# A change to a kernel

A Trainium2 kernel in raw Bass. Each change is traced through the code before it is run; then its result is given, and at the end why.

## The reference

~~~python
import numpy as np
import jax
import jax.numpy as jnp
def _softmax(x, axis=-1):
    return jax.nn.softmax(x, axis=axis)
def _gelu(x):
    return jax.nn.gelu(x, approximate=True)
def _silu(x):
    return jax.nn.silu(x)
def _sigmoid(x):
    return jax.nn.sigmoid(x)
def _layernorm(x, axis=-1, eps=1e-05):
    m = jnp.mean(x, axis=axis, keepdims=True)
    v = jnp.var(x, axis=axis, keepdims=True)
    return (x - m) / jnp.sqrt(v + eps)
def _scatter_add(tgt, idx, src, axis=0):
    return tgt.at[idx].add(src)
def _segment_sum(src, seg, n):
    return jax.ops.segment_sum(src, seg, n)
kernel_name = 'mk_adj_preln_d1_adj_r2_d9f50c'
def setup_inputs(seed: int=0):
    np.random.seed(seed)
    _w = jnp.asarray
    def _rec_inputs():
        import jax
        import jax.numpy as jnp
        _gk = jax.random.key(seed)
        x = -0.000929 + 1 * jax.random.normal(jax.random.fold_in(_gk, 1), (8192, 64), jnp.float32)
        _a = jax.random.bernoulli(jax.random.fold_in(_gk, 2), 0.000488281, (8192, 8192))
        _a = jnp.logical_or(_a, jnp.swapaxes(_a, -1, -2))
        _a = jnp.logical_or(_a, jnp.eye(8192, dtype=bool))
        _af = _a.astype(jnp.float32)
        adj = _af
        return (x, adj)
    x, adj = _rec_inputs()
    def _L0_gnn_setup():
        import jax, jax.numpy as jnp
        import numpy as np
        N = 8192
        D_IN = 64
        D_OUT = 64
        EDGE_P = 0.002
        key = jax.random.key(seed)
        kx, ka, kw = jax.random.split(key, 3)
        X = jax.random.normal(kx, (N, D_IN), dtype=jnp.float32)
        adj = (jax.random.uniform(ka, (N, N)) < EDGE_P).astype(jnp.float32)
        W = jax.random.normal(kw, (D_OUT, 2 * D_IN), dtype=jnp.float32) * (1.0 / np.sqrt(2 * D_IN))
        return {'X': X, 'adj': adj, 'W': W}
    _L0_gnn_all = _L0_gnn_setup()
    _L0_gnn_in = {k: v for k, v in _L0_gnn_all.items() if k in ('W',)}
    del _L0_gnn_all
    return {'x': x, 'adj': adj, 'L0_gnn_W': _L0_gnn_in['W']}
def reference(x, adj, L0_gnn_W):
    import jax
    import jax.numpy as jnp
    def _L0_gnn_ref(X, adj, W):
        import jax, jax.numpy as jnp
        import numpy as np
        N = 8192
        D_IN = 64
        D_OUT = 64
        EDGE_P = 0.002
        deg = jnp.sum(adj, axis=1, keepdims=True)
        nb_agg = adj @ X / jnp.maximum(deg, 1.0)
        X_cat = jnp.concatenate([X, nb_agg], axis=1)
        out = X_cat @ W.T
        return jax.nn.relu(out)
    h = jnp.maximum(_layernorm(x, axis=-1), 0.0)
    x = x + _L0_gnn_ref(h, adj, L0_gnn_W)
    return x
_drawn_inputs = setup_inputs
def setup_inputs(seed=0):
    import zlib
    import numpy as np
    out = dict(_drawn_inputs(seed))
    spreads = {}
    factors = {}
    for name, (base, spread) in spreads.items():
        noise = np.random.default_rng([zlib.crc32(name.encode()), seed]).standard_normal(out[name].shape)
        drawn = base * np.exp(spread * noise) if base else spread * noise
        out[name] = jnp.asarray(drawn.astype(out[name].dtype))
    for name, factor in factors.items():
        out[name] = (out[name] * factor).astype(out[name].dtype)
    return out
~~~

## The kernel

This version passes the check below. Lines that stand in the diff are not repeated here, as marked.

~~~python
import concourse.bass as bass
from concourse import mybir
from contextlib import ExitStack
def gnn_layer(nc: bass.Bass, x: bass.AP, adj: bass.AP, adj_parts: bass.AP, w: bass.AP, out: bass.AP):
    F32 = mybir.dt.float32
    ALU = mybir.AluOpType
    ACT = mybir.ActivationFunctionType
    AX = mybir.AxisListType
    P = 128
    D = w.shape[1]
    NT = x.shape[1] // D
    RING = adj.shape[1]
    PIECE = adj.shape[3]
    NG, _, C = out.shape
    PARTS = adj_parts.shape[0]
    PC = C // PARTS
    S = 4
    SLOTS = RING // S
    CHUNK = S * PIECE
    NP = adj.shape[0] * RING // (NG - 1)
    NCH = NP // S
    TP = NT // NP
# ... lines 23 to 28 stand in the diff
    BPC = CW // C
    MPB = C // P
# ... lines 31 to 42 stand in the diff
            return ctx.enter_context(nc.sbuf_tensor(name, shape, F32))
        def bank(name):
            return ctx.enter_context(nc.psum_tensor(name, [P, C], F32))
        def sem(name):
            return ctx.enter_context(nc.semaphore(name))
        ring = sb("ring", [P, RING * PIECE])
# ... lines 49 to 59 stand in the diff
        w2 = sb("w2", [P, P])
        neg_mean = sb("neg_mean", [P, NT])
        var = sb("var", [P, NT])
        std = sb("std", [P, NT])
        rstd = sb("rstd", [P, NT])
# ... lines 65 to 88 stand in the diff
        var_ready = sem("var_ready")
        std_ready = sem("std_ready")
        h_ready = sem("h_ready")
        x_transposed = sem("x_transposed")
# ... lines 93 to 108 stand in the diff
        def piece(j):
            return ring[:, j * PIECE:(j + 1) * PIECE]
        def slot(k):
            return ring[:, k % SLOTS * CHUNK:(k % SLOTS + 1) * CHUNK]
        def of_slot(k):
# ... lines 114 to 134 stand in the diff
                sp.dma_start(slot(k), src).then_inc(slot_landed[k % SLOTS], 16)
# ... lines 136 to 145 stand in the diff
                    sp.wait_ge(pieces_used, WHOLE + (m + 1) * S)
                    sp.wait_ge(pieces_added, WHOLE + (m + 1) * S)
                sp.dma_start(ring[:, at:at + width],
                             last_chunks[1, m][:, at % CHUNK:at % CHUNK + width]).then_inc(tail_landed[i], 16)
        @block.gpsimd
        def _(pool):
            nc.gpsimd.memset(w1[:, :], 0.0).then_inc(acc_read, 1)
# ... lines 153 to 161 stand in the diff
            act.wait_ge(w_zeroed, 1)
            for half in range(2):
                q = slice(half * D, (half + 1) * D)
                act.dma_start(w1[q, q], w[0:D, :]).then_inc(w_landed, 16)
                act.dma_start(w2[q, q], w[D:2 * D, :]).then_inc(w_landed, 16)
            def square(c):
                act.wait_ge(centred, c + 1)
                if c >= 2:
                    act.wait_ge(var_ready, c - 1)
                nc.scalar.activation(sq[:, c % 2 * CW:(c % 2 + 1) * CW], xh[:, c * CW:(c + 1) * CW],
                                     ACT.Square).then_inc(squared, 1)
            def root_of_var(c):
                act.wait_ge(var_ready, c + 1)
                nc.scalar.activation(std[:, c * CT:(c + 1) * CT], var[:, c * CT:(c + 1) * CT],
                                     ACT.Sqrt).then_inc(std_ready, 1)
            def copy_out(c, filled, banks, dst, done):
                for b in range(BPC):
                    act.wait_ge(filled, c * BPC + b + 1)
                    at = c * CW + b * C
# ... lines 181 to 186 stand in the diff
                copy_out(c, projected, p_mm, proj, proj_ready)
            x_out(0)
            square(0)
            x_out(1)
            square(1)
            root_of_var(0)
# ... lines 193 to 228 stand in the diff
        def _(dve):
            chain = [0]
            def step(ins):
                chain[0] += 1
                ins.then_inc(ln_chain, 1)
                dve.wait_ge(ln_chain, chain[0])
            def view(t, c):
                return t[:, c * CW:(c + 1) * CW].rearrange("p (t f) -> p t f", f=D)
            def over_features(t, c):
                return t[:, c * CT:(c + 1) * CT].unsqueeze(2).to_broadcast([P, CT, D])
            def centre(c):
                dve.wait_ge(x_landed[c], 16)
                m = neg_mean[:, c * CT:(c + 1) * CT]
                step(nc.vector.tensor_reduce(m, view(xh, c), AX.X, ALU.add))
                step(nc.vector.tensor_scalar(m, m, -1.0 / D, None, ALU.mult))
                dve.wait_ge(x_transposed, (c + 1) * BPC)
                nc.vector.tensor_tensor(view(xh, c), view(xh, c), over_features(neg_mean, c),
                                        ALU.add).then_inc(centred, 1)
            def variance(c):
                dve.wait_ge(squared, c + 1)
                v = var[:, c * CT:(c + 1) * CT]
                s = sq[:, c % 2 * CW:(c % 2 + 1) * CW].rearrange("p (t f) -> p t f", f=D)
                step(nc.vector.tensor_reduce(v, s, AX.X, ALU.add))
                nc.vector.tensor_scalar(v, v, 1.0 / D, EPS, ALU.mult, ALU.add).then_inc(var_ready, 1)
            def normalise(c):
                dve.wait_ge(std_ready, c + 1)
                q = slice(c * CT, (c + 1) * CT)
                step(nc.vector.reciprocal(rstd[:, q], std[:, q]))
                step(nc.vector.tensor_tensor(corr[:, q], var[:, q], rstd[:, q], ALU.mult))
                step(nc.vector.tensor_tensor(corr[:, q], corr[:, q], rstd[:, q], ALU.mult))
                step(nc.vector.tensor_scalar(corr[:, q], corr[:, q], -0.5, 1.5, ALU.mult, ALU.add))
                step(nc.vector.tensor_tensor(rstd[:, q], rstd[:, q], corr[:, q], ALU.mult))
                nc.vector.scalar_tensor_tensor(view(xh, c), view(xh, c), 0.0, over_features(rstd, c),
                                               ALU.max, ALU.mult).then_inc(h_ready, 1)
            centre(0)
            centre(1)
            variance(0)
            centre(2)
            normalise(0)
            variance(1)
            centre(3)
            normalise(1)
            variance(2)
            normalise(2)
            variance(3)
            normalise(3)
            def accumulate(to, so_far, js, before, past=0):
                for i, j in enumerate(js):
                    fresh = so_far is not acc and so_far is not lead
                    if not fresh:
                        dve.wait_ge(pieces_added, before)
# ... lines 280 to 310 stand in the diff
                dve.wait_ge(finish_chain, n * STEPS + 4)
                nc.vector.scalar_tensor_tensor(here, tmp, 0.0, here, ALU.max, ALU.add).then_inc(finished, 1)
            open_group(0, 0)
# ... lines 314 to 372 stand in the diff
            def transposes(c, src, banks, done):
                for b in range(BPC):
                    for i in range(MPB):
# ... lines 376 to 405 stand in the diff
                    pe.wait_ge(x_t_ready, (c - 1) * BPC)
                transposes(c, xh, x_banks[c % 2], x_transposed)
            for c in range(CH):
                pe.wait_ge(h_ready, c + 1)
# ... lines 410 to 498 stand in the diff
    from concourse import mybir
    from concourse.bass_utils import run_bass_kernel_spmd
    n, d = x.shape
    rows, halves, pairs, ring, pieces, parts = 128, 2, 4, 16, 32, 2
    tiles = n // rows
    groups = tiles // (halves * pairs)
    a = np.asarray(adj).reshape(rows, groups, pairs, halves, rows, tiles)
    whole = a[:, :-1].reshape(rows, groups - 1, pairs, halves, rows, pieces, tiles // pieces)
    last = a[:, -1].reshape(rows, parts, pairs // parts, halves, rows, ring, tiles // ring)
    arrays = {
        "x": np.ascontiguousarray(np.asarray(x).reshape(rows, tiles * d)),
        "adj": np.ascontiguousarray(whole.transpose(1, 5, 4, 6, 3, 2, 0)).reshape(
            (groups - 1) * pieces // ring, ring, rows, -1),
        "adj_parts": np.ascontiguousarray(last.transpose(1, 5, 4, 6, 3, 2, 0)).reshape(parts, ring, rows, -1),
        "w": np.ascontiguousarray(np.asarray(L0_gnn_W).T),
    }
    nc = bacc.Bacc("TRN2", target_bir_lowering=False, num_devices=1)
    aps = {k: nc.dram_tensor(k, v.shape, mybir.dt.from_np(v.dtype), kind="ExternalInput").ap()
           for k, v in arrays.items()}
    out = nc.dram_tensor("out", (groups, halves * d, pairs * rows), mybir.dt.float32, kind="ExternalOutput").ap()
    gnn_layer(nc, aps["x"], aps["adj"], aps["adj_parts"], aps["w"], out)
    r = run_bass_kernel_spmd(nc, [arrays], core_ids=[0])
    y = r.results[0]["out"].reshape(groups, halves, d, pairs, rows)
    return np.ascontiguousarray(y.transpose(4, 0, 3, 1, 2)).reshape(n, d)
~~~

## The check

Each version is built for the chip and then run in the instruction-level simulator with its race detector on. The run must end, and the outputs must be finite and agree with the reference within bounds. A version can fail by a data race, a semaphore race, a deadlock, NaN or inf, wrong values, a read of memory that it has not written, or a refusal by the build. The simulator fills memory that was never written with NaN and refuses most reads of bytes that still belong to an earlier tile.

## Change 1, to the kernel above

~~~diff
--- before.py
+++ after.py
@@ -23,6 +23,7 @@
     TL = NT // RING
     LEAD = 2
     DIRECT = 4
+    PART_DIRECT = 2
     CH = 4
     CT = NT // CH
     CW = CT * D
@@ -31,12 +32,15 @@
     EPS = 1e-5
     STEPS = 4
     LAST = NG - 1
+    Q4 = P // S
     def by_group(a):
-        a = a.rearrange("(g r) (j s) p c -> g (r j) (s p c)", r=NP // RING, s=S)
-        return a.rearrange("g j (q e) -> g j q e", q=P)
+        a = a.rearrange("(g r) (j a v) p c -> g (r j) v a (p c)", r=NP // RING, a=S, v=TL // TP)
+        return a.rearrange("g j v a (b e) -> g j v a b e", b=Q4)
     chunks = by_group(adj)
     chunks_ahead = by_group(adj[NP // RING:])
-    last_chunks = adj_parts.rearrange("r (j s) p c -> r j (s p c)", s=S).rearrange("r j (q e) -> r j q e", q=P)
+    last_chunks = adj_parts.rearrange("r (j a) p c -> r j (a p c)", a=S).rearrange("r j (q e) -> r j q e", q=P)
+    def chunk(of, g, k):
+        return of[g, k // 2, k % 2]
     ctx = ExitStack()
     with ctx:
         def sb(name, shape):
@@ -49,11 +53,14 @@
         acc = sb("acc", [P, PIECE])
         lead = sb("lead", [P, PIECE])
         proj = sb("proj", [P, NT * D])
-        proj_more = sb("proj_more", [P, NT * D // 2])
         h_t = sb("h_t", [P, NT * D])
         x_t = sb("x_t", [P, NT * D])
         agg_sb = sb("agg_sb", [P, C])
         tmp_sb = sb("tmp_sb", [P, C])
+        quarters_sb = sb("quarters_sb", [P, C])
+        pick = sb("pick", [P, P + D])
+        pair = sb("pair", [P, D])
+        hp_more = sb("hp_more", [P, C])
         ident = sb("ident", [P, P])
         ones = sb("ones", [P, D])
         w1 = sb("w1", [P, P])
@@ -65,24 +72,25 @@
         corr = sb("corr", [P, NT])
         xh = proj
         sq = acc
-        HALF = NT * D // 2
-        def proj_last(tile):
-            at = tile * D
-            return x_t[:, at:at + D] if at < HALF else proj_more[:, at - HALF:at - HALF + D]
         agg = bank("agg")
         deg = bank("deg")
         x_tr = [bank(f"x_tr{i}") for i in range(BPC)]
         h_tr = [bank(f"h_tr{i}") for i in range(BPC)]
         p_mm = [bank(f"p_mm{i}") for i in range(BPC)]
         x_banks = [x_tr, [agg, deg]]
-        p2_banks = [h_tr, p_mm]
         root = x_tr[0]
+        quarters = x_tr[1]
+        Q = P // 4
+        joined = h_tr[0]
+        hp = [[agg_sb, tmp_sb], [quarters_sb, hp_more]]
         x_landed = [sem(f"x_landed{c}") for c in range(CH)]
         w_landed = sem("w_landed")
         slot_landed = [sem(f"slot_landed{s}") for s in range(SLOTS)]
         w_zeroed = sem("w_zeroed")
         ident_zeroed = sem("ident_zeroed")
         consts_ready = sem("consts_ready")
+        pick_zeroed = sem("pick_zeroed")
+        pair_made = sem("pair_made")
         ln_chain = sem("ln_chain")
         centred = sem("centred")
         squared = sem("squared")
@@ -93,16 +101,18 @@
         h_transposed = sem("h_transposed")
         projected = sem("projected")
         x_t_ready = sem("x_t_ready")
+        hp_ready = sem("hp_ready")
         h_t_ready = sem("h_t_ready")
         proj_ready = sem("proj_ready")
-        projected_last = sem("projected_last")
-        proj_last_ready = sem("proj_last_ready")
         pieces_used = sem("pieces_used")
         pieces_added = sem("pieces_added")
         acc_read = sem("acc_read")
         finished = sem("finished")
+        quarters_read = sem("quarters_read")
+        deg_ready = sem("deg_ready")
         root_ready = sem("root_ready")
         agg_read = sem("agg_read")
+        joined_ready = sem("joined_ready")
         finish_chain = sem("finish_chain")
         out_stored = sem("out_stored")
         block = ctx.enter_context(nc.Block())
@@ -114,21 +124,22 @@
             return range(k % SLOTS * S, k % SLOTS * S + S)
         def landed(g, k):
             return g * (16 * NCH // SLOTS) + 16 * (k // SLOTS + 1)
-        TAIL = ([(2 * i * PIECE, 2 * PIECE) for i in range(4)] + [(i * PIECE, PIECE) for i in range(8, RING - 1)]
-                + [((RING - 1) * PIECE, PIECE // 2), ((RING - 1) * PIECE + PIECE // 2, PIECE // 4),
-                   ((RING - 1) * PIECE + 3 * PIECE // 4, PIECE // 4)])
+        HALF, QUARTER = PIECE // 2, PIECE // 4
+        TAIL = ([(2 * i * PIECE, 2 * PIECE) for i in range(4)] + [(i * PIECE, PIECE) for i in range(8, RING - 2)]
+                + [((RING - 2) * PIECE + i * HALF, HALF) for i in range(3)]
+                + [((RING - 1) * PIECE + i * QUARTER, QUARTER) for i in range(2, 4)])
         tail_landed = [sem(f"tail_landed{i}") for i in range(len(TAIL))]
-        PART_DIRECT = (11, 12)
-        TAIL_DIRECT = (7, 8)
-        CLOSED = RING - 4
+        TAIL_DIRECT = (6, 7)
+        CLOSED = 8
         WHOLE = LAST * NP
-        FOLDED = WHOLE + RING + CLOSED + 7
+        FOLDS = 2 * (RING - CLOSED) - 2
+        FOLDED = WHOLE + RING + CLOSED + FOLDS + 1
         @block.sync
         def _(sp):
             for c in range(CH):
                 sp.dma_start(xh[:, c * CW:(c + 1) * CW], x[:, c * CW:(c + 1) * CW]).then_inc(x_landed[c], 16)
             for k in range(SLOTS):
-                sp.dma_start(slot(k), chunks[0, k]).then_inc(slot_landed[k], 16)
+                sp.dma_start(slot(k), chunk(chunks, 0, k)).then_inc(slot_landed[k], 16)
             def reload(g, k, src):
                 sp.wait_ge(pieces_used, g * NP + (k + 1) * S)
                 sp.wait_ge(pieces_added, g * NP + (k + 1) * S)
@@ -136,10 +147,10 @@
             with sp.Fori(0, LAST - 1) as g:
                 for k in range(NCH):
                     ahead = k + SLOTS
-                    reload(g, k, chunks[g, ahead] if ahead < NCH else chunks_ahead[g, ahead - NCH])
+                    reload(g, k, chunk(chunks, g, ahead) if ahead < NCH else chunk(chunks_ahead, g, ahead - NCH))
             for k in range(NCH):
                 ahead = k + SLOTS
-                reload(LAST - 1, k, chunks[LAST - 1, ahead] if ahead < NCH else last_chunks[0, ahead - NCH])
+                reload(LAST - 1, k, chunk(chunks, LAST - 1, ahead) if ahead < NCH else last_chunks[0, ahead - NCH])
             for i, (at, width) in enumerate(TAIL):
                 m = at // CHUNK
                 if at % CHUNK == 0:
@@ -153,9 +164,23 @@
             nc.gpsimd.memset(w2[:, :], 0.0).then_inc(w_zeroed, 1)
             nc.gpsimd.memset(ones[:, :], 1.0).then_inc(finished, 1)
             nc.gpsimd.memset(ident[:, :], 0.0).then_inc(ident_zeroed, 1)
+            nc.gpsimd.memset(pick[:, :], 0.0).then_inc(pick_zeroed, 1)
+            nc.gpsimd.memset(pair[:, :], 0.0).then_inc(pair_made, 1)
             pool.wait_ge(ident_zeroed, 1)
             nc.gpsimd.affine_select(out=ident[:, :], in_=ident[:, :], compare_op=ALU.not_equal, fill=1.0, base=0,
                                     pattern=[[-1, P]], channel_multiplier=1).then_inc(consts_ready, 1)
+            pool.wait_ge(pick_zeroed, 1)
+            for i in range(4):
+                pool.wait_ge(consts_ready, 2 * i + 1)
+                nc.gpsimd.memset(pick[i * Q:i * Q + 1, i // 2 * D:(i // 2 + 1) * D], 1.0).then_inc(consts_ready, 1)
+                pool.wait_ge(consts_ready, 2 * i + 2)
+                nc.gpsimd.memset(pick[i * Q:i * Q + 1, P:P + D], 1.0).then_inc(consts_ready, 1)
+            for i in range(2):
+                pool.wait_ge(pair_made, i + 1)
+                if i == 0:
+                    pool.wait_ge(consts_ready, 9)
+                nc.gpsimd.affine_select(out=pair[:, :], in_=pair[:, :], compare_op=ALU.not_equal, fill=1.0,
+                                        base=-i * D, pattern=[[-1, D]], channel_multiplier=1).then_inc(pair_made, 1)
         @block.scalar
         def _(act):
             act.wait_ge(acc_read, 1)
@@ -181,6 +206,15 @@
                     nc.scalar.copy(dst[:, at:at + C], banks[b][:, :]).then_inc(done, 1)
             def x_out(c):
                 copy_out(c, x_transposed, x_banks[c % 2], x_t, x_t_ready)
+            def hp_out(c):
+                if c >= 2:
+                    act.wait_ge(projected, (c - 1) * BPC)
+                for b in range(BPC):
+                    act.wait_ge(h_transposed, c * BPC + b + 1)
+                    for v in range(2):
+                        src = h_tr[b][:, :].rearrange("f (a v b s) -> f v a b s", a=2, v=2, s=S)[:, v]
+                        dst = hp[c % 2][v][:, :].rearrange("f (s a b) -> f a b s", s=S, a=S)[:, 2 * b:2 * b + 2]
+                        nc.scalar.copy(dst, src).then_inc(hp_ready, 1)
             def h_out(c):
                 copy_out(c, h_transposed, h_tr, h_t, h_t_ready)
             def p_out(c):
@@ -193,36 +227,44 @@
             square(2)
             x_out(2)
             root_of_var(1)
+            hp_out(0)
             h_out(0)
             p_out(0)
             x_out(3)
             square(3)
             root_of_var(2)
+            hp_out(1)
             h_out(1)
             p_out(1)
             root_of_var(3)
+            hp_out(2)
             h_out(2)
             p_out(2)
+            hp_out(3)
             h_out(3)
             p_out(3)
-            def copy_aggregate(used, n, width):
+            def copy_aggregate(used):
                 act.wait_ge(pieces_used, used)
-                nc.scalar.copy(agg_sb[:, 0:width], agg[:, 0:width]).then_inc(agg_read, 1)
-                act.wait_ge(finished, n + 2)
+                nc.scalar.copy(agg_sb[:, :], agg[:, :]).then_inc(agg_read, 1)
+            def copy_quarters(n):
+                act.wait_ge(acc_read, n + 2)
+                nc.scalar.copy(quarters_sb[:, :], quarters[:, :]).then_inc(quarters_read, 1)
             with act.Fori(0, LAST - 1) as g:
-                copy_aggregate(g * NP + NP, g, C)
+                copy_aggregate(g * NP + NP)
+                copy_quarters(g)
+                act.wait_ge(finished, g + 2)
                 act.dma_start(out[g], x_t[:, bass.ts(g, C)]).then_inc(out_stored, 16)
-            act.wait_ge(out_stored, 16 * (LAST - 1))
-            for f in range(CH * BPC):
-                act.wait_ge(projected_last, f + 1)
-                at = f * C
-                dst = x_t[:, at:at + C] if at < HALF else proj_more[:, at - HALF:at - HALF + C]
-                nc.scalar.copy(dst, p2_banks[f // 2 % 2][f % 2][:, :]).then_inc(proj_last_ready, 1)
-            copy_aggregate(WHOLE, LAST - 1, C)
+            copy_aggregate(WHOLE)
+            copy_quarters(LAST - 1)
+            act.wait_ge(finished, LAST + 1)
             act.dma_start(out[LAST - 1], x_t[:, (LAST - 1) * C:LAST * C]).then_inc(out_stored, 16)
-            copy_aggregate(WHOLE + RING, LAST, PC)
+            copy_aggregate(WHOLE + RING)
+            copy_quarters(LAST)
+            act.wait_ge(finished, LAST + 2)
             act.dma_start(out[LAST][:, 0:PC], x_t[:, LAST * C:LAST * C + PC]).then_inc(out_stored, 16)
-            copy_aggregate(WHOLE + 2 * RING, LAST + 1, PC)
+            copy_quarters(LAST + 1)
+            copy_aggregate(WHOLE + 2 * RING)
+            act.wait_ge(finished, LAST + 3)
             act.dma_start(out[LAST][:, PC:C], x_t[:, LAST * C + PC:NG * C]).then_inc(out_stored, 16)
             act.wait_ge(out_stored, 16 * (LAST + PARTS))
         @block.vector
@@ -280,31 +322,32 @@
                     grown = 1 + fresh + (past if i == len(js) - 1 else 0)
                     nc.vector.tensor_tensor(to[:, :], so_far[:, :], piece(j), ALU.add).then_inc(pieces_added, grown)
                     before, so_far = before + grown, to
-            def open_group(g, before):
-                for k in range(LEAD):
+            def open_group(g, before, chunks_led=LEAD):
+                for k in range(chunks_led):
                     dve.wait_ge(slot_landed[k % SLOTS], landed(g, k))
                     if k == 0:
                         accumulate(lead, piece(0), of_slot(0)[1:], before)
                     else:
                         accumulate(lead, lead, of_slot(k), before + k * S)
-            def rest_of_group(g, before):
-                for k in range(LEAD, NCH):
-                    if k == DIRECT:
+            def rest_of_group(g, before, first=LEAD, end=NCH, direct=DIRECT):
+                for k in range(first, end):
+                    if k == direct:
                         continue
                     dve.wait_ge(slot_landed[k % SLOTS], landed(g, k))
-                    if k == LEAD:
+                    if k == first:
                         dve.wait_ge(acc_read, g + 1)
-                    accumulate(acc, lead if k == LEAD else acc, of_slot(k), before + k * S,
-                               past=S if k == DIRECT - 1 else 0)
-            def finish(n, width, columns):
+                    accumulate(acc, lead if k == first else acc, of_slot(k), before + k * S,
+                               past=S if k + 1 == direct else 0)
+            def finish(n, columns, aggregated, ready):
+                width = columns.stop - columns.start if isinstance(columns, slice) else C
                 tmp, here = tmp_sb[:, 0:width], x_t[:, columns]
-                dve.wait_ge(acc_read, n + 2)
+                dve.wait_ge(deg_ready, n + 1)
                 nc.vector.tensor_scalar(tmp, deg[:, 0:width], 1.0, None, ALU.max).then_inc(finish_chain, 1)
                 dve.wait_ge(finish_chain, n * STEPS + 1)
                 nc.vector.reciprocal(tmp, tmp).then_inc(finish_chain, 1)
                 dve.wait_ge(finish_chain, n * STEPS + 2)
-                dve.wait_ge(agg_read, n + 1)
-                nc.vector.tensor_tensor(tmp, agg_sb[:, 0:width], tmp, ALU.mult).then_inc(finish_chain, 1)
+                dve.wait_ge(*ready)
+                nc.vector.tensor_tensor(tmp, aggregated[:, 0:width], tmp, ALU.mult).then_inc(finish_chain, 1)
                 dve.wait_ge(finish_chain, n * STEPS + 3)
                 dve.wait_ge(root_ready, n + 1)
                 nc.vector.tensor_tensor(tmp, tmp, root[:, 0:width], ALU.add).then_inc(finish_chain, 1)
@@ -314,59 +357,45 @@
             with dve.Fori(0, LAST - 1) as g:
                 rest_of_group(g, g * NP)
                 open_group(g + 1, g * NP + NP)
-                finish(g, C, bass.ts(g, C))
+                finish(g, bass.ts(g, C), agg_sb, (agg_read, g + 1))
             rest_of_group(LAST - 1, (LAST - 1) * NP)
-            open_group(LAST, WHOLE)
-            finish(LAST - 1, C, slice((LAST - 1) * C, LAST * C))
-            done, so_far = WHOLE + LEAD * S, lead
-            for m in range(LEAD, SLOTS):
-                dve.wait_ge(slot_landed[m], landed(LAST, m))
-                if m == LEAD:
-                    dve.wait_ge(acc_read, LAST + 1)
-                for j in of_slot(m):
-                    if j in PART_DIRECT:
-                        continue
-                    past = len(PART_DIRECT) if j + 1 == PART_DIRECT[0] else 0
-                    accumulate(acc, so_far, [j], done, past)
-                    done, so_far = done + 1 + past, acc
+            open_group(LAST, WHOLE, 1)
+            finish(LAST - 1, slice((LAST - 1) * C, LAST * C), agg_sb, (agg_read, LAST))
+            rest_of_group(LAST, WHOLE, first=1, end=SLOTS, direct=PART_DIRECT)
+            done = WHOLE + RING
             dve.wait_ge(tail_landed[0], 16)
             accumulate(lead, piece(0), [1], done)
             dve.wait_ge(tail_landed[1], 16)
             accumulate(lead, lead, [2, 3], done + 2)
-            finish(LAST, PC, slice(LAST * C, LAST * C + PC))
-            done, so_far = done + 4, lead
+            finish(LAST, slice(LAST * C, LAST * C + PC), joined, (joined_ready, 1))
+            done += 4
+            dve.wait_ge(tail_landed[2], 16)
+            dve.wait_ge(acc_read, LAST + 2)
+            accumulate(acc, lead, [4], done)
+            accumulate(acc, acc, [5], done + 1, past=len(TAIL_DIRECT))
+            done += 2 + len(TAIL_DIRECT)
+            assert done == WHOLE + RING + CLOSED
+            half = lead[:, 0:HALF]
             for i, (at, width) in enumerate(TAIL):
-                here = [j for j in range(at // PIECE, (at + width) // PIECE) if j not in TAIL_DIRECT]
-                if not here or not 4 <= here[0] < CLOSED:
+                if at < CLOSED * PIECE or width < HALF:
                     continue
                 dve.wait_ge(tail_landed[i], 16)
-                if so_far is lead:
-                    dve.wait_ge(acc_read, LAST + 2)
-                past = len(TAIL_DIRECT) if here[-1] + 1 == TAIL_DIRECT[0] else 0
-                accumulate(acc, so_far, here, done, past)
-                done, so_far = done + len(here) + past, acc
-            assert done == WHOLE + RING + CLOSED
-            half = lead[:, 0:PIECE // 2]
-            quarter, other = lead[:, 0:PIECE // 4], lead[:, PIECE // 4:PIECE // 2]
-            for i, (at, width) in enumerate(TAIL):
-                if at < CLOSED * PIECE or width < PIECE // 2:
-                    continue
-                dve.wait_ge(tail_landed[i], 16)
-                for first in range(at, at + width, PIECE // 2):
-                    mine = ring[:, first:first + PIECE // 2]
+                for first in range(at, at + width, HALF):
                     if first == CLOSED * PIECE:
                         continue
                     if done == WHOLE + RING + CLOSED:
-                        before = ring[:, first - PIECE // 2:first]
+                        before = ring[:, first - HALF:first]
                     else:
                         before = half
                         dve.wait_ge(pieces_added, done)
-                    nc.vector.tensor_tensor(half, before, mine, ALU.add).then_inc(pieces_added, 1)
+                    nc.vector.tensor_tensor(half, before, ring[:, first:first + HALF],
+                                            ALU.add).then_inc(pieces_added, 1)
                     done += 1
             dve.wait_ge(pieces_added, done)
-            nc.vector.tensor_tensor(quarter, quarter, other, ALU.add).then_inc(pieces_added, 1)
+            nc.vector.tensor_tensor(lead[:, 0:QUARTER], lead[:, 0:QUARTER], lead[:, QUARTER:HALF],
+                                    ALU.add).then_inc(pieces_added, 1)
             assert done + 1 == FOLDED
-            finish(LAST + 1, PC, slice(LAST * C + PC, NG * C))
+            finish(LAST + 1, slice(LAST * C + PC, NG * C), joined, (joined_ready, 2))
         @block.tensor
         def _(pe):
             pe.wait_ge(consts_ready, 1)
@@ -376,30 +405,78 @@
                         at = c * CW + (b * MPB + i) * P
                         last = nc.tensor.transpose(banks[b][:, i * P:(i + 1) * P], src[:, at:at + P], ident[:, :])
                     last.then_inc(done, 1)
-            by_chunk = h_t[:, :].rearrange("k (m q s) -> k m q s", q=P, s=S)
-            by_last = h_t[:, :].rearrange("k (m a u b s) -> k m a u b s", a=S, u=TL // 2, s=S, b=P // S)
             def project(c):
+                pe.wait_ge(hp_ready, 2 * BPC * (c + 1))
+                if c == 0:
+                    pe.wait_ge(w_landed, 64)
                 for b in range(BPC):
-                    pe.wait_ge(h_t_ready, c * BPC + b + 1)
                     if c >= 1:
                         pe.wait_ge(proj_ready, (c - 1) * BPC + b + 1)
                     for i in range(MPB):
-                        m, s = divmod((c * BPC + b) * MPB + i, S)
-                        last = nc.tensor.matmul(p_mm[b][:, i * P:(i + 1) * P], by_chunk[:, m, :, s], w2[:, :],
-                                                start=True, stop=True)
+                        s, v = divmod(b * MPB + i, 2)
+                        last = nc.tensor.matmul(p_mm[b][:, i * P:(i + 1) * P], hp[c % 2][v][:, s * P:(s + 1) * P],
+                                                w2[:, :], start=True, stop=True)
                     last.then_inc(projected, 1)
-            def project_last():
-                for f in range(CH * BPC):
-                    if f >= 4:
-                        pe.wait_ge(proj_last_ready, f - 3)
-                    for i in range(MPB):
-                        j, u = divmod(f * MPB + i, TL // 2)
-                        m, s = divmod(j, S)
-                        for a in range(S):
-                            last = nc.tensor.matmul(
-                                p2_banks[f // 2 % 2][f % 2][a * P // S:(a + 1) * P // S, i * P:(i + 1) * P],
-                                by_last[:, m, a, u, :, s], w2[:, :], start=True, stop=True)
-                    last.then_inc(projected_last, 1)
+            def proj_of(tile):
+                return proj[:, tile * D:(tile + 1) * D]
+            def aggregate(k, i):
+                at = slot(k)[:, i * PIECE:(i + 1) * PIECE].rearrange("p (t h c) -> p t h c", t=TP, h=2)
+                for t in range(TP):
+                    for half in range(2):
+                        last = nc.tensor.matmul(agg[half * D:(half + 1) * D, :],
+                                                proj_of((k // 2 * S + i) * TL + k % 2 * TP + t), at[:, t, half, :],
+                                                start=(k == i == t == 0),
+                                                stop=(k == NCH - 1 and i == S - 1 and t == TP - 1))
+                return last
+            def aggregate_part(at, width):
+                tiles = width * TL // PIECE
+                for t in range(tiles):
+                    tile = at * TL // PIECE + t
+                    last = nc.tensor.matmul(agg[tile % 2 * D:(tile % 2 + 1) * D, :], proj_of(tile),
+                                            ring[:, at + t * C:at + (t + 1) * C],
+                                            start=(tile < 2), stop=(tile >= NT - 2))
+                return last
+            def degrees(src, first=False, final=False):
+                tiles = src.shape[1] // (2 * C)
+                at = src.rearrange("p (t h c) -> p t h c", t=tiles, h=2)
+                for t in range(tiles):
+                    for half in range(2):
+                        i = 2 * half + t % 2
+                        last = nc.tensor.matmul(quarters[i * Q:(i + 1) * Q, :], ones[:, 0:Q], at[:, t, half, :],
+                                                start=(first and t < 2), stop=(final and t >= tiles - 2))
+                return last
+            def degrees_part(src, first=False, final=False):
+                tiles = src.shape[1] // C
+                for t in range(tiles):
+                    i = t % 4
+                    last = nc.tensor.matmul(quarters[i * Q:(i + 1) * Q, :], ones[:, 0:Q], src[:, t * C:(t + 1) * C],
+                                            start=(first and t < 4), stop=(final and t >= tiles - 4))
+                return last
+            def add_quarters(n):
+                pe.wait_ge(quarters_read, n + 1)
+                return nc.tensor.matmul(deg[:, :], pick[:, 0:P], quarters_sb[:, :], start=True, stop=True)
+            def add_quarters_part(n):
+                pe.wait_ge(quarters_read, n + 1)
+                for half in range(2):
+                    last = nc.tensor.matmul(deg[half * D:(half + 1) * D, 0:PC], pick[:, P:P + D],
+                                            quarters_sb[:, half * PC:(half + 1) * PC], start=True, stop=True)
+                return last
+            def degrees_on(src):
+                for t in range(src.shape[1] // C):
+                    for half in range(2):
+                        at = t * C + half * PC
+                        last = nc.tensor.matmul(deg[half * D:(half + 1) * D, 0:PC], ones[:, :], src[:, at:at + PC],
+                                                start=False, stop=True, skip_group_check=True)
+                return last
+            def join(n):
+                pe.wait_ge(agg_read, n + 1)
+                for half in range(2):
+                    last = nc.tensor.matmul(joined[half * D:(half + 1) * D, 0:PC], pair[:, :],
+                                            agg_sb[:, half * PC:(half + 1) * PC], start=True, stop=True)
+                last.then_inc(joined_ready, 1)
+            def root_term(columns, width):
+                nc.tensor.matmul(root[:, 0:width], w1[:, :], h_t[:, columns], start=True,
+                                 stop=True).then_inc(root_ready, 1)
             for c in range(CH):
                 pe.wait_ge(x_landed[c], 16)
                 if c >= 2:
@@ -410,89 +487,85 @@
                 if c >= 1:
                     pe.wait_ge(h_t_ready, c * BPC)
                 transposes(c, xh, h_tr, h_transposed)
-                if c == 0:
-                    pe.wait_ge(w_landed, 64)
                 project(c)
-            pe.wait_ge(x_t_ready, CH * BPC)
+                if c == 1:
+                    pe.wait_ge(x_t_ready, CH * BPC)
+                    pe.wait_ge(slot_landed[0], landed(0, 0))
+                    aggregate(0, 0)
+                if c == 2:
+                    aggregate(0, 1)
+            for i in range(2, S):
+                last = aggregate(0, i)
+            last.then_inc(pieces_used, S)
             pe.wait_ge(proj_ready, CH * BPC)
-            def aggregate(src, tiles, first, weights, width):
-                at = src.rearrange("p (t h c) -> p t h c", t=tiles, h=2)
-                for t in range(tiles):
-                    for half in range(2):
-                        last = nc.tensor.matmul(agg[half * D:(half + 1) * D, 0:width], weights(first + t),
-                                                at[:, t, half, :], start=(first + t == 0), stop=(first + t == NT - 1))
-                return last
-            def degrees(src, tiles, width, first=False, final=False):
-                at = src.rearrange("p (t h c) -> p t h c", t=tiles, h=2)
-                for t in range(tiles):
-                    for half in range(2):
-                        last = nc.tensor.matmul(deg[half * D:(half + 1) * D, 0:width], ones[:, :], at[:, t, half, :],
-                                                start=(first and t == 0), stop=(final and t == tiles - 1))
-                return last
-            def proj_whole(tile):
-                return proj[:, tile * D:(tile + 1) * D]
+            pe.wait_ge(consts_ready, 9)
+            pe.wait_ge(pair_made, 3)
             def whole_chunk(g, k):
                 pe.wait_ge(slot_landed[k % SLOTS], landed(g, k))
                 if k == DIRECT:
                     pe.wait_ge(finished, g + 1)
-                    for i, j in enumerate(of_slot(k)):
-                        degrees(piece(j), TP, C, first=(i == 0))
-                aggregate(slot(k), S * TP, k * S * TP, proj_whole, C).then_inc(pieces_used, S)
-            def close(sums, width, tiles, columns):
-                pe.wait_ge(pieces_added, sums)
-                nc.tensor.matmul(root[:, 0:width], w1[:, :], h_t[:, columns], start=True,
-                                 stop=True).then_inc(root_ready, 1)
-                degrees(acc[:, :], tiles, width, final=True).then_inc(acc_read, 1)
-            whole_chunk(0, 0)
+                    degrees(slot(k), first=True)
+                for i in range(S):
+                    last = aggregate(k, i)
+                last.then_inc(pieces_used, S)
             with pe.Fori(0, LAST - 1) as g:
                 for k in range(1, NCH):
                     whole_chunk(g, k)
                 pe.wait_ge(agg_read, g + 1)
-                whole_chunk(g + 1, 0)
-                close(g * NP + NP, C, TP, bass.ts(g, C))
+                pe.wait_ge(slot_landed[0], landed(g + 1, 0))
+                for i in range(S):
+                    last = aggregate(0, i)
+                    if i == S - 2:
+                        root_term(bass.ts(g, C), C)
+                        pe.wait_ge(pieces_added, g * NP + NP)
+                        degrees(acc[:, :], final=True).then_inc(acc_read, 1)
+                last.then_inc(pieces_used, S)
+                add_quarters(g).then_inc(deg_ready, 1)
             for k in range(1, NCH):
                 whole_chunk(LAST - 1, k)
-                if k == DIRECT:
-                    project_last()
-            pe.wait_ge(proj_last_ready, CH * BPC)
             pe.wait_ge(agg_read, LAST)
             for m in range(SLOTS):
                 pe.wait_ge(slot_landed[m], landed(LAST, m))
-                for j in of_slot(m):
-                    if j in PART_DIRECT:
-                        if j == PART_DIRECT[0]:
-                            pe.wait_ge(finished, LAST + 1)
-                        degrees(piece(j), TL, PC, first=(j == PART_DIRECT[0]))
-                    last = aggregate(piece(j), TL, j * TL, proj_last, PC)
+                if m == PART_DIRECT:
+                    pe.wait_ge(finished, LAST + 1)
+                    degrees_part(slot(m), first=True)
+                for i in range(S):
+                    last = aggregate_part(m * CHUNK + i * PIECE, PIECE)
+                    if m == 0 and i == S - 2:
+                        root_term(slice((LAST - 1) * C, LAST * C), C)
+                        pe.wait_ge(pieces_added, WHOLE)
+                        degrees(acc[:, :], final=True).then_inc(acc_read, 1)
                 last.then_inc(pieces_used, S)
                 if m == 0:
-                    close(WHOLE, C, TP, slice((LAST - 1) * C, LAST * C))
+                    add_quarters(LAST - 1).then_inc(deg_ready, 1)
             pe.wait_ge(agg_read, LAST + 1)
             for i, (at, width) in enumerate(TAIL):
                 pe.wait_ge(tail_landed[i], 16)
-                src = ring[:, at:at + width]
-                tiles = width * TL // PIECE
-                if at // PIECE in TAIL_DIRECT and width == PIECE:
-                    degrees(src, tiles, PC)
-                if width == 2 * PIECE and at // PIECE + 1 in TAIL_DIRECT:
-                    pe.wait_ge(finished, LAST + 2)
-                    degrees(src[:, PIECE:2 * PIECE], TL, PC, first=True)
-                if width < PIECE // 2:
-                    if i == len(TAIL) - 1:
-                        degrees(src, tiles, PC)
-                        pe.wait_ge(pieces_added, FOLDED)
-                        degrees(lead[:, 0:PIECE // 4], TL // 4, PC, final=True).then_inc(acc_read, 1)
-                    else:
-                        degrees(src, tiles, PC)
-                last = aggregate(src, tiles, at * TL // PIECE, proj_last, PC)
+                if at == TAIL_DIRECT[0] * PIECE:
+                    degrees_part(ring[:, at:at + width], first=True)
+                if width == QUARTER:
+                    degrees_on(ring[:, at:at + width])
+                if i == len(TAIL) - 1:
+                    pe.wait_ge(pieces_added, FOLDED)
+                    degrees_on(lead[:, 0:QUARTER]).then_inc(deg_ready, 1)
+                last = aggregate_part(at, width)
                 if i == 0:
-                    close(WHOLE + RING, PC, TL, slice(LAST * C, LAST * C + PC))
+                    pe.wait_ge(finished, LAST + 1)
+                    root_term(slice(LAST * C, LAST * C + PC), PC)
+                    pe.wait_ge(pieces_added, WHOLE + RING)
+                    degrees_part(acc[:, :], final=True).then_inc(acc_read, 1)
+                if i == 1:
+                    add_quarters_part(LAST).then_inc(deg_ready, 1)
+                    join(LAST)
                 if at == CLOSED * PIECE:
                     pe.wait_ge(pieces_added, WHOLE + RING + CLOSED)
-                    degrees(acc[:, :], TL, PC)
-                    nc.tensor.matmul(root[:, 0:PC], w1[:, :], h_t[:, LAST * C + PC:NG * C], start=True,
-                                     stop=True).then_inc(root_ready, 1)
+                    degrees_part(acc[:, :], final=True).then_inc(acc_read, 1)
+                    pe.wait_ge(finished, LAST + 2)
+                    root_term(slice(LAST * C + PC, NG * C), PC)
+                if at == (CLOSED + 1) * PIECE:
+                    add_quarters_part(LAST + 1)
             last.then_inc(pieces_used, RING)
+            join(LAST + 1)
 def kernel(x, adj, L0_gnn_W):
     import numpy as np
     import concourse.bacc as bacc
~~~

### Trace

1. The diff by hunk.
 - Constants: `PART_DIRECT = 2`; `Q4`; `by_group` is regrouped into `v a (b e)`; `chunk(of, g, k)` is new.
 - SBUF: `proj_more` goes; `quarters_sb`, `pick`, `pair` and `hp_more` come.
 - PSUM aliases: `quarters = x_tr[1]`, `joined = h_tr[0]`; `p2_banks` goes.
 - Semaphores: `pick_zeroed`, `pair_made`, `hp_ready`, `quarters_read`, `deg_ready` and `joined_ready` come; the `proj_last` pair goes.
 - `TAIL`, `TAIL_DIRECT`, `CLOSED` and `FOLDED` are recut.
 - Pool builds `pick` and `pair`; ACT gains `hp_out` and `copy_quarters`; DVE tail and `finish` are rewritten.
 - PE: projection, aggregation, degrees, `join` and the tail are rewritten.

2. Sizes: NT=64, RING=16, PIECE=2048, NP=32, NCH=8, TP=2, TL=4, C=512, PC=256, NG=8, LAST=7, BPC=2, MPB=4. SBUF bytes: ring 131072; acc and lead 16384; proj, h_t, x_t 49152; four 2 KiB buffers 8192; pick, pair, ident, ones, w1, w2 2816; five statistics 1280. The total is 208896 against about 212992 usable, and 3072 less than before. PSUM stays at eight banks.

3. Does the new layout match the new projection? Slot k, partition 32a+b, sub-piece s holds row 4b+s of piece 8(k//2)+2a+k%2, so tile 16m+4a+2v+t with m=k//2, v=k%2. `hp_out` splits bank columns as `(a v b s)`, where the transpose index is 2a'+v and the row is 4b+s; the target is `(s a b)` at a=2b'+a'. `s, v = divmod(b * MPB + i, 2)` then puts the result in proj tile 16m+4s+2v+t. `proj_of((k // 2 * S + i) * TL + k % 2 * TP + t)` reads exactly that. The last group's partition is also (a,b), with tile 16m+4a+u read as `proj_of` 16m+4s+u. One projection serves both.

4. The load source is `[4,32,8192]` and the target `[128,8192]`: equal counts and the same order. Whether the builder takes unequal ranks is not printed.

5. Prologue. `hp_out(2)` overwrites hp[0] after `projected` >= 2, which is project(0). project(c) waits `hp_ready` 4(c+1), so hp copies are read before transposes(c+1) overwrite h_tr. Early `aggregate(0, 0)` at c=1 reads proj tiles 0 and 1: project(1) already waited `proj_ready` 2, so chunk 0 is in proj. Bank agg held x chunks 1 and 3; `x_t_ready` 8 closes their reads. ACT reaches `x_out(3)` before `hp_out(1)`, and PE issued all x transposes earlier, so no cycle.

6. Removed wait: project used to wait on every `h_t_ready` count; now the largest is 6 (c=3). `root_term` for groups 6 and 7 reads h_t columns 3072 to 4095, written by `h_out(3)`, and `join` rewrites h_tr[0], which that copy read. Is this unordered? `h_out(3)` stands ahead of `p_out(3)` on ACT, and PE waits `proj_ready` 8, incremented by `p_out(3)`. The Trainium skill (PSUM) calls the ScalarE queue strict FIFO, and updates attached to an engine instruction fire on its completion. With FIFO execution the earlier copies precede the increment. The page does not state completion order for ACT as flatly as for matmuls, so this is the thinnest place.

7. Pool constants: `consts_ready` goes 1 (ident), then 2 to 9, each memset waiting on the previous value; `pair_made` goes 1, 2, 3. PE waits 9 and 3. `pick` holds ones at rows 0, 32, 64, 96: columns 0–63 for quarters 0,1 and 64–127 for 2,3, plus an all-quarters block. `pair[p,j]` is 1 at p=j and p=j+64. No value can be met by two unordered increments.

8. Whole-group degrees: i=2*half+t%2, and `start=(first and t < 2)` starts each quarter once; acc has two tiles, so each quarter stops once. Each quarter is its own 32-partition quadrant, so a start does not clear another quarter's written bits. `pick[:, 0:P]` sums quarters 0,1 into half 0 and 2,3 into half 1. Correct.

9. Reuse in the loop, g=0: `acc_read` 1 from Pool becomes 2 at the final degrees; `copy_quarters(0)` waits 2; `add_quarters` waits `quarters_read` 1; finish waits `deg_ready` 1; `finished` becomes 2. At g=1 chunk 4, PE waits `finished` 2 before restarting quarters; root and deg are rewritten after that. ACT waits `finished` g+2 before the next agg_sb and quarters_sb copies. Chunk 0 of g+1 waits `agg_read` g+1. Middle trip g=3 has the same offsets. PE increments `pieces_used` before waiting `quarters_read`, so ACT is never starved.

10. Last group, part 0. `open_group(LAST, WHOLE, 1)` adds 4; k=1 waits `acc_read` 8 (1+6+1) and adds 4+4 for the direct slot 2; k=3 gives WHOLE+16. PE slot 2 waits `finished` 8, so quarters were copied. `deg_ready` 7 serves finish(6), whose root is the seventh.

11. Tail. TAIL has 15 entries covering pieces 0–15 once. Entry 0: agg restart after `agg_read` 8, acc closes part 0 as `acc_read` 9, copy_quarters(7) makes `quarters_read` 8; `add_quarters_part` gives `deg_ready` 8 and join gives `joined_ready` 1. DVE takes 2+2, runs finish, waits `acc_read` 9, then 4 and 5 with past 2: the assert at +8 holds. Does PE at entry 4 waiting `pieces_added` block finish(7)? No, its deg, join and root terms come at entries 0 and 1.

12. Folds: pieces 8–13 give 12 halves, then three more, less the first: 14, equal to FOLDS; the quarter fold reaches FOLDED. The two loose quarters go by `degrees_on`. At piece 9 `add_quarters_part` restarts deg after `finished` 9, so `degrees_on` with `start=False` adds onto set bits. `deg_ready` 9, `agg_read` 9, `joined_ready` 2, root 9, `finished` 10 and nine stores match their waits.

13. Operands: finish reads joined, root and deg from PSUM one per instruction. `bass.ts` under `isinstance(columns, slice)` takes the C branch unless it yields a plain slice; its type is not printed. x_t is no longer overwritten by a projection, so dropping the mid-kernel `out_stored` wait leaves no reuse.

14. Weighing: values, counts and slots all close. The riskiest new access is `root_term` on h_t chunk 3, closed by `pe.wait_ge(proj_ready, CH * BPC)` through ACT's FIFO queue. A pass is the forecast; a data race there is the main alternative, then a builder refusal of the regrouped load.

Verdict before the run: it passes the check (chance of passing: 69 in 100).

### Result

The version passed the check. It also gave the right result on a Trainium2 chip.

## Why change 1 passed

A near version failed with a data race:

~~~text
RaceCondition: Single-core race (core 0)
READ(pick) without proper synchronization with prior op WRITE(pick) which is Pool instruction #13, but this READ is only synchronized with Pool instructions through #12.
Prior Instruction I-204 :  PL Memset wait:S[consts_ready]>=1 out=[dt.float32@pick_set:[[192, 1], [1, 64]]] mode=Const constant=1065353216  update:S[consts_ready]++1
[cut]
~~~

From that version to this one:

~~~diff
--- before.py
+++ after.py
@@ -499,4 +499,6 @@
             last.then_inc(pieces_used, S)
             pe.wait_ge(proj_ready, CH * BPC)
+            pe.wait_ge(consts_ready, 9)
+            pe.wait_ge(pair_made, 3)
             def whole_chunk(g, k):
                 pe.wait_ge(slot_landed[k % SLOTS], landed(g, k))
~~~

The easiest place to break is the new `pick` table. Pool writes it, but PE reads it much later in `add_quarters`. PE's first Pool wait, `pe.wait_ge(consts_ready, 1)`, reaches no further than the write of `ident`; the eight memsets that put ones in `pick` start from that value and raise it from 1 to 9. The new wait `pe.wait_ge(consts_ready, 9)` covers them all, because each memset waits for the value left by the one before. `pe.wait_ge(pair_made, 3)` does the same for `pair`.

The near version lacked both lines. Its message names I-204, a memset of one row and 64 columns of `pick` with `wait:S[consts_ready]>=1`: the first of the eight, at `i = 0`. The read was ordered only through Pool instruction #12, while this memset is #13. The message does not name the reader; it is likely `add_quarters`, which waits only for `quarters_read`. Other semaphores bring PE no order after these memsets. The deciding rule comes from the code and the message: a reader needs a wait covering the last write, and `consts_ready` 1 is reached before any one is written to `pick`.

The Trainium skill likewise says engines meet only through semaphores.

The trace in hindsight. The outcome and its reason were reached. Step 7 decided it: `consts_ready` counts 1, then 2 to 9, each memset waiting on the previous value, `pair_made` counts to 3, and "PE waits 9 and 3". That is the pair the near version dropped. 

Step 14 placed the greatest risk at `root_term` on h_t chunk 3; the near run shows that a wait covering the writes of `pick` was also essential, and step 7 had closed it. The result settles one doubt resting on unprinted builder behaviour: in step 4, the builder takes the source and target of unequal rank. It does not show the type of `bass.ts` in step 13, only that the branch it takes gives right values. It also shows that the checker accepts step 6's accesses as ordered.

To carry over. When a change adds a constant table built by several Pool instructions on an existing semaphore, check that the reading engine waits for the count after the last write; an earlier wait for a lower count of that semaphore covers only the earlier writes.
